# A change to a kernel

A Trainium2 kernel in raw Bass. Each change is traced through the code before it is run; then its result is given, and at the end why.

## The inputs

From the reference program:

~~~python
kernel_name = 'mk_seq_postln_d1_jaxref_r4_48e3b0'
~~~

The reference program's inputs, by name, type and shape:

~~~text
L0_attn_x: float32 [1, 2048, 512]
L0_attn_w_q: float32 [512, 512]
L0_attn_w_k: float32 [512, 512]
L0_attn_w_v: float32 [512, 512]
L0_attn_w_o: float32 [512, 512]
L0_ffn_w_gate: int8 [512, 2048]
L0_ffn_w_up: int8 [512, 2048]
L0_ffn_w_down: int8 [2048, 512]
L0_ffn_s_gate: float32 [2048]
L0_ffn_s_up: float32 [2048]
L0_ffn_s_down: float32 [512]
~~~

## The kernel

This version passes the check below. Parts that the changes do not touch are left out, as marked.

~~~python
from contextlib import ExitStack
import concourse.bass as bass
from concourse import mybir
ALU = mybir.AluOpType
ACT = mybir.ActivationFunctionType
AX_X = mybir.AxisListType.X
F32 = mybir.dt.float32
F32R = mybir.dt.float32r
BF16 = mybir.dt.bfloat16
I8 = mybir.dt.int8
I32 = mybir.dt.int32
P = 128
# ... lines 13 to 15 left out
HD = 32
KC = C // P
HG = P // HD
G = C // P
BLK = 512
NB = T // BLK
TB = BLK // P
QGRP = 128
SCALE = float(HD) ** -0.5
# ... lines 25 to 27 left out
MROW = 3 * HD
# ... lines 29 to 32 left out
def quantize_tile(dve, nc, raw, quant, sign, small, step, base, sign_done, nth, signs):
    nc.vector.tensor_reduce(small[:, 0:4], raw.rearrange("p (g c) -> p g c", c=QGRP), AX_X, ALU.add,
                            apply_absolute_value=True).then_inc(step, 1)
    dve.wait_ge(step, base + 1)
    nc.vector.tensor_scalar(small[:, 4:8], small[:, 0:4], 1.0 / QGRP, W_EPS, ALU.mult, ALU.max).then_inc(step, 1)
    dve.wait_ge(step, base + 2)
    nc.vector.tensor_scalar(small[:, 8:12], small[:, 4:8], 0.5, None, ALU.mult).then_inc(step, 1)
    dve.wait_ge(step, base + 3)
    dve.wait_ge(sign_done, nth)
    for g in range(C // QGRP):
        cols = slice(g * QGRP, (g + 1) * QGRP)
        last = nc.vector.tensor_scalar(quant[:, cols], quant[:, cols], small[:, 8 + g:9 + g], None, ALU.is_gt)
    last.then_inc(step, 1)
    dve.wait_ge(step, base + 4)
    for g in range(C // QGRP):
        cols = slice(g * QGRP, (g + 1) * QGRP)
        last = nc.vector.scalar_tensor_tensor(quant[:, cols], quant[:, cols], small[:, 4 + g:5 + g], sign[:, cols],
                                              ALU.mult, ALU.mult)
    last.then_inc(signs, 1)
def project_program(nc, x, w_qkv, w_o, rope, parts, v_all, wo_hi, wo_lo, ident, spare):
    NT = 3 * G
    NP = 2 * G + TB
    NR = 2 * G
    with ExitStack() as ctx:
        def sb(name, shape, dt):
            return ctx.enter_context(nc.sbuf_tensor("pj_" + name, shape, dt))
        def sem(name):
            return ctx.enter_context(nc.semaphore("pj_" + name))
# ... lines 61 to 70 left out
        turned = sb("turned", [P, 2, BLK], F32)
# ... lines 72 to 74 left out
        ps_t = ctx.enter_context(nc.psum_tensor("pj_ps_t", [P, KC, BLK], F32))
        ps_o = ctx.enter_context(nc.psum_tensor("pj_ps_o", [P, 4, BLK], F32))
        ident_zero, ident_ready, passed = sem("ident_zero"), sem("ident_ready"), sem("passed")
        w_loaded, w_sign, wo_sign = [sem(f"w_loaded{j}") for j in range(4)], sem("w_sign"), sem("wo_sign")
        w_step, w_signs, w_sub, w_ste = sem("w_step"), sem("w_signs"), sem("w_sub"), sem("w_ste")
        w_turned, w_hi_done, w_lo_done = sem("w_turned"), sem("w_hi_done"), sem("w_lo_done")
        wo_loaded, wo_step, wo_signs, wo_sub, wo_ste = (
            sem("wo_loaded"), sem("wo_step"), sem("wo_signs"), sem("wo_sub"), sem("wo_ste"))
        wo_turned, wo_hi_done, wo_lo_done = sem("wo_turned"), sem("wo_hi_done"), sem("wo_lo_done")
        x_loaded, rope_loaded = sem("x_loaded"), sem("rope_loaded")
        x_turned, x_hi_done, x_lo_done = sem("x_turned"), sem("x_hi_done"), sem("x_lo_done")
        prod_ready, prod_copied = sem("prod_ready"), sem("prod_copied")
        turn_done, cos_done, sin_done, rope_done = sem("turn_done"), sem("cos_done"), sem("sin_done"), sem("rope_done")
        split_hi, split_lo, stored = sem("split_hi"), sem("split_lo"), [sem(f"stored{i}") for i in range(4)]
# ... lines 89 to 91 left out
        def tiles(eng, first, then):
            def body(i, last):
                for j in range(4):
                    if not (last and j + LEAD >= 4):
                        first(i * 4 + (j + LEAD), (j + LEAD) % 4)
                    then(i * 4 + j, j)
            for n in range(LEAD):
                first(n, n)
# ... lines 100 to 102 left out
        with nc.Block() as block:
            @block.sync
            def _(sp):
# ... lines 106 to 109 left out
                for s in stored:
                    sp.sem_inc(s, 16)
# ... lines 112 to 120 left out
                def body(b, last):
                    for i in range(NR):
                        if i == 4 and not last:
# ... lines 124 to 127 left out
                    if not last:
# ... lines 129 to 139 left out
            def _(pool):
# ... lines 141 to 147 left out
                pool.sem_inc(w_ste, W4)
                pool.sem_inc(wo_ste, O1)
                pool.sem_inc(split_lo, O4)
                nc.gpsimd.memset(ident[:], 0.0).then_inc(ident_zero, 1)
                pool.wait_ge(ident_zero, 1)
                nc.gpsimd.affine_select(out=ident[:], in_=ident[:], compare_op=ALU.not_equal, fill=1.0, base=0,
# ... lines 154 to 157 left out
                with pool.Fori(0, NB) as b:
# ... lines 159 to 164 left out
                    for i in range(NR):
                        pool.wait_ge(prod_copied, b * NP + (O4 + i + 1))
                        pool.wait_ge(rope_done, b * NR + (i + 1))
                        nc.gpsimd.tensor_tensor(by_cos[:, i % 2, :], proj[:, i % 2, :], rope_t[:, 0, :],
                                                ALU.mult).then_inc(cos_done, 1)
# ... lines 170 to 173 left out
            def _(pe):
                pe.sem_inc(w_turned, W4)
                pe.sem_inc(x_turned, KC4)
                pe.sem_inc(wo_turned, O1)
                pe.wait_ge(ident_ready, 1)
                with pe.Fori(0, NT // 4) as i:
                    for j in range(4):
                        pe.wait_ge(w_ste, i * 4 + (W4 + j + 1))
                        pe.wait_ge(w_lo_done, i * 4 + (j + 1))
                        for k in range(KC):
                            last = nc.tensor.transpose(ps_t[:, j, k * P:(k + 1) * P],
                                                       w_q[:, j, 0, k * P:(k + 1) * P], ident[:])
                        last.then_inc(w_turned, 1)
                pe.wait_ge(w_lo_done, NT + W4)
                with pe.Fori(0, NB) as b:
                    pe.wait_ge(x_loaded, b * 16 + 16)
                    pe.wait_ge(wo_lo_done, b + O1)
                    for k in range(KC):
                        pe.wait_ge(x_lo_done, b * KC + (k + 1))
                        for t in range(TB):
                            last = nc.tensor.transpose(ps_t[:, k, t * P:(t + 1) * P],
                                                       x_nat[:, t, k * P:(k + 1) * P], ident[:])
                        last.then_inc(x_turned, 1)
                    for i in range(NP):
# ... lines 198 to 202 left out
                        for n, (w, m) in enumerate(terms):
                            for k in range(KC):
# ... lines 205 to 207 left out
                                if i < NR:
                                    lhs, rhs = w[:, i, k, :], m[:, k, :]
                                else:
                                    lhs, rhs = w[:, k, (i - NR) * P:(i - NR + 1) * P], m[:, 2 * G:3 * G, k, :]
                                last = nc.tensor.matmul(ps_o[:, i % 4, :], lhs, rhs,
                                                        start=(n == 0 and k == 0), stop=(n == 2 and k == KC - 1))
                        last.then_inc(prod_ready, 1)
                        if i == WO_AT:
                            pe.wait_ge(wo_ste, b + (O1 + 1))
                            for k in range(KC):
                                last = nc.tensor.transpose(ps_t[:, 0, k * P:(k + 1) * P],
                                                           w_q[:, 0, 0, k * P:(k + 1) * P], ident[:])
                            last.then_inc(wo_turned, 1)
            @block.scalar
            def _(act):
                act.sem_inc(prod_copied, O4)
# ... lines 224 to 228 left out
                def high_weights(n, j):
                    act.wait_ge(w_turned, n + (W4 + 1))
                    nc.scalar.activation(wt_hi[:, n, :, :], ps_t[:, j, :].rearrange("p (k c) -> p k c", c=P),
                                         ACT.Copy).then_inc(w_hi_done, 1)
                tiles(act, sign, high_weights)
                with act.Fori(0, NB) as b:
                    for k in range(KC):
                        act.wait_ge(x_turned, b * KC + (KC4 + k + 1))
                        nc.scalar.activation(xt_hi[:, k, :], ps_t[:, k, :], ACT.Copy).then_inc(x_hi_done, 1)
# ... lines 238 to 241 left out
                    def high(i):
                        act.wait_ge(rope_done, b * NR + (R2 + i + 1))
                        act.wait_ge(stored[i % 4], b * (16 * NR // 4) + 16 * (i // 4 + 1))
                        nc.scalar.activation(split[:, i % 4, 0, :], rotated[:, i % 2, :], ACT.Copy).then_inc(split_hi, 1)
                    for i in range(NP):
                        act.wait_ge(prod_ready, b * NP + (i + 1))
                        if i < NR:
                            act.wait_ge(rope_done, b * NR + (i + 1))
                            nc.scalar.activation(proj[:, i % 2, :], ps_o[:, i % 4, :],
                                                 ACT.Copy).then_inc(prod_copied, 1)
                        else:
                            nc.scalar.activation(v_all[:, b * TB + (i - NR), :], ps_o[:, i % 4, :],
                                                 ACT.Copy).then_inc(prod_copied, 1)
                        if 1 <= i <= NR:
                            high(i - 1)
                        if i == WO_AT + 1:
                            act.wait_ge(wo_turned, b + (O1 + 1))
                            nc.scalar.activation(wo_hi[:, b, :, :], ps_t[:, 0, :].rearrange("p (k c) -> p k c", c=P),
                                                 ACT.Copy).then_inc(wo_hi_done, 1)
            @block.vector
            def _(dve):
                dve.sem_inc(w_lo_done, W4)
                dve.sem_inc(wo_lo_done, O1)
                dve.sem_inc(x_lo_done, KC4)
                dve.sem_inc(rope_done, R2)
# ... lines 267 to 275 left out
                swap = [(r + HD // 2) % HD for r in range(HD)]
                with dve.Fori(0, NB) as b:
# ... lines 278 to 285 left out
                    for i in range(NR):
                        dve.wait_ge(prod_copied, b * NP + (O4 + i + 1))
                        dve.sem_inc(passed, 1)
                        nc.vector.stream_shuffle(turned[:, i % 2, :], proj[:, i % 2, :], swap).then_inc(turn_done, 1)
                        dve.wait_ge(turn_done, b * NR + (i + 1))
                        nc.vector.tensor_tensor(turned[:, i % 2, :], turned[:, i % 2, :], rope_t[:, 1, :],
                                                ALU.mult).then_inc(sin_done, 1)
                        dve.wait_ge(sin_done, b * NR + (i + 1))
                        dve.wait_ge(cos_done, b * NR + (i + 1))
                        if i >= 2:
                            dve.wait_ge(split_lo, b * NR + (O4 + i - 1))
                        nc.vector.tensor_tensor(rotated[:, i % 2, :], by_cos[:, i % 2, :], turned[:, i % 2, :],
                                                ALU.add).then_inc(rope_done, 1)
                        if i == WO_AT + 2:
                            dve.wait_ge(wo_hi_done, b + 1)
                            nc.vector.tensor_tensor(wo_lo[:, b, :, :], ps_t[:, 0, :].rearrange("p (k c) -> p k c", c=P),
                                                    wo_hi[:, b, :, :].bitcast(F32), ALU.subtract).then_inc(wo_lo_done, 1)
AU = [16 * (b + 1) for b in range(NB)]
# ... lines 304 to 353 stand in the diff
            return ctx.enter_context(nc.sbuf_tensor("at_" + name, shape, dt))
        def sem(name):
            return ctx.enter_context(nc.semaphore("at_" + name))
# ... lines 357 to 363 stand in the diff
        ones = sb("ones", [P, HD], F32)
        part_max = sb("part_max", [P, 2, TB * HG, NB], F32)
# ... lines 366 to 372 stand in the diff
        ps_y = ctx.enter_context(nc.psum_tensor("at_ps_y", [P, BLK], F32))
        ps_l = ctx.enter_context(nc.psum_tensor("at_ps_l", [P, BLK], F32))
        const_step, consts_ready, ones_rows = sem("const_step"), sem("consts_ready"), sem("ones_rows")
        q_loaded = [sem(f"q_loaded{b}") for b in range(NB)]
        k_loaded = [sem(f"k_loaded{b}") for b in range(NB)]
        v_loaded = [sem(f"v_loaded{b}") for b in range(NB)]
        unit_ready, unit_drained = sem("unit_ready"), sem("unit_drained")
        max_step, max_ready, max_turned, max_placed = (
# ... lines 381 to 388 stand in the diff
        def passes(eng, body):
            with eng.Fori(0, G - 1) as g:
                body(g, False)
            body(G - 1, True)
        def before(m):
            return PH + ORDINAL[m]
        with nc.Block() as block:
            @block.gpsimd
            def _(pool):
                nc.gpsimd.memset(tail[:], 0.0).then_inc(const_step, 1)
                nc.gpsimd.memset(strip[:], 0.0).then_inc(const_step, 1)
                pool.wait_ge(const_step, 2)
                for r in range(2):
                    nc.gpsimd.affine_select(out=tail[:], in_=tail[:], compare_op=ALU.not_equal, fill=1.0,
                                            base=-MROW - r, pattern=[[-2, HG]], channel_multiplier=1).then_inc(const_step, 1)
                    pool.wait_ge(const_step, 3 + r)
                nc.gpsimd.memset(turn_in[:], 0.0).then_inc(consts_ready, 1)
                nc.gpsimd.memset(ones[:], 1.0).then_inc(consts_ready, 1)
                nc.gpsimd.affine_select(out=strip[:], in_=strip[:], compare_op=ALU.is_ge, fill=LOWEST, base=BLK - P,
                                        pattern=[[-1, BLK]], channel_multiplier=1).then_inc(consts_ready, 1)
                def body(g, last):
# ... lines 410 to 422 stand in the diff
            @block.sync
            def _(sp):
                def load(stack, b, w, g, order, done):
                    for r, part in enumerate(order):
                        src = parts[w, g, b].rearrange("(j d) r t -> d j r t", d=HD)[:, :, part, :]
                        sp.dma_start(stack[r * HD:(r + 1) * HD].bitcast(F32), src).then_inc(done, 16)
                def load_q(g, b):
                    load(q_stack[:, b, :, :], b, 0, g, (0, 0, 1), q_loaded[b])
                def load_k(g, b):
                    load(k_stack[:, :, b * BLK:(b + 1) * BLK], b, 1, g, (0, 1, 0), k_loaded[b])
                def load_v(g, b):
                    sp.dma_start(v_grp[:, b * TB:(b + 1) * TB, :],
                                 v_all[:, b * TB:(b + 1) * TB, bass.ds(g * P, P)]).then_inc(v_loaded[b], 16)
                for b in range(NB):
                    load_q(0, b)
                    load_k(0, b)
# ... lines 439 to 454 stand in the diff
                    if len(ring) >= 2:
                        s, per, v = ring[-2]
                        pe.wait_ge(s, g * per + v)
                def unit(g, gq, m, u, drained):
                    j, qt, c = units(m)[u]
                    if u == 0:
                        pe.wait_ge(q_loaded[m], gq * LOADS + LOADS)
                    if u % (TB * HG) == 0:
                        pe.wait_ge(k_loaded[c], gq * LOADS + LOADS)
                    wait_bank(g)
                    w = BLK if c < m else (qt + 1) * P
                    nc.tensor.matmul(ps_m[:, len(ring) % 2, 0:w],
                                     q_stack[0:MROW, m, j, qt * P:(qt + 1) * P],
                                     k_stack[0:MROW, j, c * BLK:c * BLK + w], start=True, stop=True).then_inc(unit_ready, 1)
                    ring.append((unit_drained, NA, drained))
                def turn_maxima(g, m, n):
                    wait_bank(g)
                    pe.wait_ge(max_ready, g * NB + n)
                    for qt in range(TB):
                        last = nc.tensor.transpose(ps_m[:, len(ring) % 2, qt * P:(qt + 1) * P],
                                                   turn_in[:, m % 2, qt, :], ident[:])
                    last.then_inc(max_turned, 1)
                    ring.append((max_placed, NB, n))
                for m in range(PH):
                    for u in range(AU[m]):
                        unit(0, 0, m, u, (m * AU[0]) + u + 1)
                    turn_maxima(0, m, m + 1)
                pe.wait_ge(ones_rows, 2)
                def body(g, last):
                    del ring[:]
                    ring.extend([(unit_drained, NA, U0), (max_placed, NB, PH)])
                    drained = U0
                    for step in pass_order(last):
# ... lines 488 to 495 stand in the diff
                            lo = first_query(t)
                            for j in (2 * pair, 2 * pair + 1):
                                last_mm = nc.tensor.matmul(ps_s[:, j, lo:BLK], k_stack[:, j, i * P:(i + 1) * P],
                                                           q_stack[:, b, j, lo:BLK], start=True, stop=True)
# ... lines 500 to 521 stand in the diff
                            _, m, u = step
                            drained += 1
                            unit(g, g if m >= 2 else g + 1, m, u, drained)
                        elif kind == "turn":
                            turn_maxima(g, step[1], before(step[1]) + 1)
                passes(pe, body)
            @block.scalar
            def _(act):
                def place_maxima(g, m, n, r):
                    act.wait_ge(max_turned, g * NB + n)
# ... lines 532 to 538 stand in the diff
                place_maxima(0, 0, 1, AU[0])
                place_maxima(0, 1, 2, AU[0] + 1 + AU[1])
                def body(g, last):
                    r = 0
                    for step in pass_order(last):
                        if step[0] == "scores":
                            _, t, pair = step
# ... lines 546 to 560 stand in the diff
                            place_maxima(g, step[1], before(step[1]) + 1, r)
                            r += 1
                passes(act, body)
# ... lines 564 to 569 stand in the diff
                dve.wait_ge(consts_ready, 3)
                def drain_unit(g, m, u, r, drained, spilled):
                    j, qt, c = units(m)[u]
                    dve.wait_ge(unit_ready, g * NA + drained)
                    out = part_max[:, m % 2, qt * HG + j, c:c + 1]
                    if c < m:
                        nc.vector.tensor_reduce(out, ps_m[:, r % 2, :], AX_X, ALU.max).then_inc(unit_drained, 1)
                    else:
                        w = (qt + 1) * P
                        if len(spilled) >= 2:
                            dve.wait_ge(unit_drained, g * NA + spilled[-2])
                        dve.sem_inc(passed, 1)
                        nc.vector.tensor_tensor_reduce(spill[:, len(spilled) % 2, 0:w], ps_m[:, r % 2, 0:w],
                                                       strip[:, BLK - w:BLK], 1.0, LOWEST, ALU.add, ALU.max,
                                                       out).then_inc(unit_drained, 1)
                        spilled.append(drained)
                def finish_maxima(g, m, n, drained):
# ... lines 587 to 593 left out
                    to = turn_in[:, buf, :, MROW:MROW + 2 * HG].rearrange("p t (j r) -> p t j r", r=2)
                    hi = neg_max_hi[:, buf, :].bitcast(F32).rearrange("p (t j) -> p t j", j=HG)
                    nc.vector.tensor_copy(to[:, :, :, 0], hi)
                    nc.vector.tensor_tensor(to[:, :, :, 1], neg_max[:, buf, :].rearrange("p (t j) -> p t j", j=HG), hi,
                                            ALU.subtract).then_inc(max_ready, 1)
                spilled, drained = [], 0
                for m in range(PH):
                    for u in range(AU[m]):
                        drained += 1
                        drain_unit(0, m, u, drained - 1 + m, drained, spilled)
                    finish_maxima(0, m, m + 1, drained)
                def body(g, last):
                    r, drained, spilled = 0, U0, []
                    for step in pass_order(last):
                        kind = step[0]
                        if kind == "max":
                            drained += 1
                            drain_unit(g, step[1], step[2], r, drained, spilled)
                            r += 1
                        elif kind == "finish":
# ... lines 614 to 630 stand in the diff
    with ExitStack() as ctx:
        def sb(name, shape, dt):
            return ctx.enter_context(nc.sbuf_tensor("op_" + name, shape, dt))
        def sem(name):
            return ctx.enter_context(nc.semaphore("op_" + name))
        w_i8 = sb("w_i8", [P, 2, INTER // 4], I32)
        y_hi = sb("y_hi", [P, 2, KC, P], F32R)
        y_lo = sb("y_lo", [P, 2, KC, P], F32R)
        x_in = sb("x_in", [P, 2, C], F32)
        res = sb("res", [P, 2, C], F32)
        stats = sb("stats", [P, 2, 6], F32)
        mean_var = sb("mean_var", [P, 2, 2], F32)
        var_eps = sb("var_eps", [P, 2], F32)
        rstd = sb("rstd", [P, 2], F32)
        half = sb("half", [P, 1], F32)
        ps_o = ctx.enter_context(nc.psum_tensor("op_ps_o", [P, 2, C], F32))
        ffn_loaded, ffn_done = [sem("ffn_loaded0"), sem("ffn_loaded1")], sem("ffn_done")
        x_loaded = [sem("xin_loaded0"), sem("xin_loaded1")]
        half_set, passed = sem("half_set"), sem("passed")
        y_hi_done, y_lo_done, out_ready = sem("y_hi_done"), sem("y_lo_done"), sem("out_ready")
        res_done, stats_done, var_done, rstd_done, x1_done = (
            sem("res_done"), sem("stats_done"), sem("var_done"), sem("rstd_done"), sem("x1_done"))
        B2 = 2
        with nc.Block() as block:
            @block.sync
            def _(sp):
# ... lines 657 to 667 left out
            def _(pool):
# ... lines 669 to 675 left out
            def _(pe):
                pe.sem_inc(out_ready, B2)
                with pe.Fori(0, TT // 2) as i:
                    for j in range(2):
                        pe.wait_ge(res_done, i * 2 + (j + 1))
                        pe.wait_ge(y_hi_done, i * 2 + (j + 1))
                        for n, (y, w) in enumerate(((y_hi, wo_hi), (y_hi, wo_lo), (y_lo, wo_hi))):
                            if n == 2:
                                pe.wait_ge(y_lo_done, i * 2 + (j + 1))
                            for k in range(KC):
                                last = nc.tensor.matmul(ps_o[:, j, :], y[:, j, k, :], w[:, :, k, :],
                                                        start=(n == 0 and k == 0), stop=(n == 2 and k == KC - 1))
                        last.then_inc(out_ready, 1)
            @block.scalar
            def _(act):
                act.sem_inc(ffn_done, B2)
                with act.Fori(0, NCH // 2) as i:
                    for j in range(2):
                        act.wait_ge(out_ready, i * 2 + (j + 1))
                        nc.scalar.activation(y_hi[:, j, :, :], y_all[:, :, bass.ds((i * 2 + j) * P, P)],
                                             ACT.Copy).then_inc(y_hi_done, 1)
                        act.wait_ge(ffn_loaded[j], i * 16 + 16)
                        nc.scalar.activation(w_ffn_sb[:, i * 2 + j, :], w_i8[:, j, :].bitcast(I8), ACT.Copy).then_inc(ffn_done, 1)
                for t in range(NCH, TT):
                    act.wait_ge(out_ready, t + 1)
                    nc.scalar.activation(y_hi[:, t % 2, :, :], y_all[:, :, t * P:(t + 1) * P],
                                         ACT.Copy).then_inc(y_hi_done, 1)
            @block.vector
            def _(dve):
                dve.sem_inc(res_done, B2)
                dve.sem_inc(x1_done, B2)
                with dve.Fori(0, TT // 2) as i:
# ... lines 708 to 711 left out
                    for j in range(2):
# ... lines 713 to 720 left out
                        dve.sem_inc(passed, 1)
# ... lines 722 to 725 left out
                    for j in range(2):
                        dve.wait_ge(rstd_done, i * 2 + (j + 1))
                        nc.vector.tensor_scalar(x1_all[:, i * 2 + j, :], res[:, j, :], mean_var[:, j, 0:1], rstd[:, j:j + 1],
                                                ALU.subtract, ALU.mult).then_inc(x1_done, 1)
def ffn_program(nc, scales, s_down, out, x1_all, w_ffn_sb, ident, spare, x1t_hi, x1t_lo):
    with ExitStack() as ctx:
        def sb(name, shape, dt):
            return ctx.enter_context(nc.sbuf_tensor("ff_" + name, shape, dt))
        def sem(name):
            return ctx.enter_context(nc.semaphore("ff_" + name))
# ... lines 736 to 751 left out
        ps_gu = ctx.enter_context(nc.psum_tensor("ff_ps_gu", [P, 2, 2, BLK], F32))
        ps_d = ctx.enter_context(nc.psum_tensor("ff_ps_d", [P, TB, C], F32))
        consts_loaded, half_set, passed = sem("consts_loaded"), sem("half_set2"), sem("passed")
        blk_loaded, x1_turned, x1_hi_done, x1_lo_done = (
            sem("blk_loaded"), sem("x1_turned"), sem("x1_hi_done"), sem("x1_lo_done"))
        gate_ready, up_ready, gate_done, fuse_done, fuse_hi_done, fuse_lo_done, down_done = (
            sem("gate_ready"), sem("up_ready"), sem("gate_done"), sem("fuse_done"), sem("fuse_hi_done"),
            sem("fuse_lo_done"), sem("down_done"))
        z_scaled, z_done, stats_done, var_done, rstd_done, result_done, stored = (
            sem("z_scaled"), sem("z_done"), sem("stats_done2"), sem("var_done2"), sem("rstd_done2"),
            sem("result_done"), [sem(f"stored{t}") for t in range(TB)])
# ... lines 763 to 770 left out
        with nc.Block() as block:
            @block.sync
            def _(sp):
                for t in range(TB):
                    sp.sem_inc(stored[t], 16)
                sp.dma_start(s_gu[:], scales).then_inc(consts_loaded, 16)
                sp.dma_start(s_dn[:], s_down.unsqueeze(0).to_broadcast([P, C])).then_inc(consts_loaded, 16)
# ... lines 778 to 790 left out
            def _(pool):
                pool.sem_inc(fuse_lo_done, B2)
                nc.gpsimd.memset(half[:], -0.5).then_inc(half_set, 1)
                pool.wait_ge(half_set, 1)
                def invert(n):
                    pool.wait_ge(var_done, n)
                    nc.gpsimd.tensor_tensor(rstd[:], var_eps[:], half[:], ALU.pow).then_inc(rstd_done, 1)
                def body(b, first):
                    for o in range(NO):
# ... lines 800 to 803 left out
                        if o == NORM_AT[2] and not first:
                            invert(b)
                blocks(pool, body)
                invert(NB)
            @block.tensor
            def _(pe):
                pe.sem_inc(down_done, B2)
                def down(o, base):
                    pe.wait_ge(fuse_hi_done, base + (o + 1))
                    for n, f in enumerate((fuse_hi, fuse_lo)):
                        if n == 1:
                            pe.wait_ge(fuse_lo_done, base + (B2 + o + 1))
                        for t in range(TB):
                            last = nc.tensor.matmul(ps_d[:, t, :], f[:, o % 2, t * P:(t + 1) * P], w_down[:, o, :],
                                                    start=(o == 0 and n == 0), stop=(o == NO - 1 and n == 1))
                    last.then_inc(down_done, 1)
                def body(b, first):
                    pe.wait_ge(blk_loaded, b * 16 + 16)
                    for k in range(KC):
                        if not first:
                            pe.wait_ge((gate_done, fuse_done)[k // 2], b * NO + (k % 2 + 1))
                        for t in range(TB):
                            last = nc.tensor.transpose(ps_gu[:, k // 2, k % 2, t * P:(t + 1) * P],
                                                       x1_blk[:, t, k * P:(k + 1) * P], ident[:])
                        last.then_inc(x1_turned, 1)
                    if not first:
                        down(NO - 1, b * NO - NO)
                    for o in range(NO):
                        for s, (w, ready, free) in enumerate(((w_gate, gate_ready, gate_done), (w_up, up_ready, fuse_done))):
# ... lines 833 to 835 left out
                            for n, m in enumerate((x1t_hi, x1t_lo)):
                                for k in range(KC):
                                    if o == 0 and s == 0:
                                        pe.wait_ge((x1_hi_done, x1_lo_done)[n], b * KC + (k + 1))
                                    last = nc.tensor.matmul(ps_gu[:, s, o % 2, :], w[:, k, o * P:(o + 1) * P], m[:, k, :],
                                                            start=(n == 0 and k == 0), stop=(n == 1 and k == KC - 1))
                            last.then_inc(ready, 1)
# ... lines 843 to 849 left out
            def _(act):
                act.sem_inc(gate_done, B2)
                act.wait_ge(consts_loaded, 32)
                def body(b, first):
                    for k in range(KC):
                        act.wait_ge(x1_turned, b * KC + (k + 1))
                        nc.scalar.activation(x1t_hi[:, k, :], ps_gu[:, k // 2, k % 2, :], ACT.Copy).then_inc(x1_hi_done, 1)
                    for o in range(NO):
                        act.wait_ge(gate_ready, b * NO + (o + 1))
                        act.wait_ge(fuse_done, b * NO + (o + 1))
                        nc.scalar.activation(gate[:, o % 2, :], ps_gu[:, 0, o % 2, :], ACT.Silu,
                                             scale=s_gu[:, 0, o:o + 1]).then_inc(gate_done, 1)
                        act.wait_ge(fuse_done, b * NO + (B2 + o + 1))
                        act.wait_ge(down_done, b * NO + (o + 1))
                        nc.scalar.activation(fuse_hi[:, o % 2, :], fuse[:, o % 2, :], ACT.Copy).then_inc(fuse_hi_done, 1)
                blocks(act, body)
            @block.vector
            def _(dve):
                dve.sem_inc(z_scaled, TB)
                dve.sem_inc(fuse_done, B2)
                dve.wait_ge(consts_loaded, 32)
                def scale_down(n):
# ... lines 872 to 874 left out
                    for t in range(TB):
                        nc.vector.tensor_tensor(z[:, t, :], ps_d[:, t, :], s_dn[:], ALU.mult).then_inc(z_scaled, 1)
# ... lines 877 to 882 left out
                def aggregate(n):
                    dve.wait_ge(stats_done, n * (2 * TB) + TB)
                    dve.sem_inc(passed, 1)
# ... lines 886 to 889 left out
                def normalise(n, t):
# ... lines 891 to 894 left out
                    nc.vector.tensor_scalar(result[:, t, :], z[:, t, :], mean_var[:, t, 0:1], rstd[:, t:t + 1],
                                            ALU.subtract, ALU.mult).then_inc(result_done, 1)
                def body(b, first):
# ... lines 898 to 901 left out
                    if not first:
                        scale_down(b - 1)
                    for o in range(NO):
# ... lines 905 to 907 left out
                        nc.vector.scalar_tensor_tensor(fuse[:, o % 2, :], ps_gu[:, 1, o % 2, :], s_gu[:, 1, o:o + 1],
                                                       gate[:, o % 2, :], ALU.mult, ALU.mult).then_inc(fuse_done, 1)
                        if not first:
                            for at, step in zip(NORM_AT, (add_residual, statistics, None, normalise)):
                                if at <= o < at + TB and step:
                                    step(b - 1, o - at)
# ... lines 914 to 923 left out
def build(nc, x, w_qkv, w_o, rope, w_ffn, scales, s_down, out):
    xt = x.rearrange("(t p) c -> t p c", p=P)
    with ExitStack() as ctx:
        def sb(name, shape, dt):
            return ctx.enter_context(nc.sbuf_tensor(name, shape, dt))
        ident = sb("ident", [P, P], F32)
        y_all = sb("y_all", [P, G, T], F32)
        parts = nc.dram_tensor("parts", (2, G, NB, P, 2, BLK), F32, kind="Internal").ap()
# ... lines 932 to 942 left out
def kernel(**inputs):
# ... lines 944 to 948 left out
    inv_freq = np.float32(1) / np.power(np.float32(10000), np.arange(HD // 2, dtype=np.float32) / np.float32(HD // 2))
# ... lines 950 to 952 left out
    rope = np.tile(rope, (HG, 1, 1))
# ... lines 954 to 967 left out
    args = {n: nc.dram_tensor(n, a.shape, mybir.dt.from_np(a.dtype), kind="ExternalInput").ap() for n, a in arrays.items()}
    out = nc.dram_tensor("out", (T, C), F32, kind="ExternalOutput").ap()
# ... lines 970 to 972 left out
~~~

## The check

Each version is built for the chip and then run in the instruction-level simulator with its race detector on. The run must end, and the outputs must be finite and agree with the reference within bounds. A version can fail by a data race, a semaphore race, a deadlock, NaN or inf, wrong values, a read of memory that it has not written, or a refusal by the build. The simulator fills memory that was never written with NaN and refuses most reads of bytes that still belong to an earlier tile. The race detector takes semaphore waits and drains, with what follows from them, as order. Queue order serves between TensorE's matmuls and transposes, except in the row-tile case below; on another engine it does not order a compute instruction's write after an earlier compute instruction's read, whatever the distance. It also counts as data races, when nothing orders them, two engines on one PSUM bank and 32-partition quadrant, reads included; two matmuls from different row tiles of one tiling mode into one bank and quadrant; and two Pool instructions in which different Q7 cores both read or both write the same 16 partitions, the cores being counted from each operand's start partition. A wait on an engine's compute instruction covers its earlier compute instructions. Most reads of SBUF or PSUM bytes last written under another tensor's name are refused, padding included.

## Change 1, to the kernel above

~~~diff
--- before.py
+++ after.py
@@ -304,50 +304,110 @@
 KT = [TB * (b + 1) for b in range(NB)]
 NA, NK = sum(AU), sum(KT)
 CUM_K = [sum(KT[:b]) for b in range(NB + 1)]
-SPREAD = [(2, 1.3, 10.8), (3, 11.2, 22.8), (0, 30.5, 34.0), (1, 34.5, 39.4)]
-ORDINAL = {m: n for n, (m, _, _) in enumerate(SPREAD)}
+RING = 4
+LAG = 2
+MAXIMA = (2, 3, 0, 1)
+ORDINAL = {m: n for n, m in enumerate(MAXIMA)}
 def units(b):
     return [(j, qt, c) for c in range(b + 1) for qt in range(TB) for j in range(HG)]
-def block_of(t):
-    b = max(b for b in range(NB) if CUM_K[b] <= t)
-    return b, t - CUM_K[b]
+def block_tiles(b):
+    full, diagonal = KT[b] - TB, TB
+    return sorted(range(KT[b]), key=lambda i: i if i < full else (i - full + 0.5) * full / diagonal - 0.5 if full else i)
+TILES = [(b, i) for b in range(NB) for i in block_tiles(b)]
+DIAGONAL = [i >= KT[b] - TB for b, i in TILES]
+LAST_USE = {c: max(t for t, (b, i) in enumerate(TILES) if i // TB == c) for c in range(NB)}
+FIRST_USE = {c: min(t for t, (b, i) in enumerate(TILES) if i // TB == c) for c in range(NB)}
 def first_query(t):
-    b, i = block_of(t)
+    b, i = TILES[t]
     return max(0, i - (KT[b] - TB)) * P
+def masks_until(t):
+    return 2 * sum(DIAGONAL[:t + 1])
 def pass_order(last):
-    base, marks = [], []
-    for t in range(NK + 1):
+    SIGNAL = 0.2
+    keys = []
+    for t in range(NK + LAG):
         if t < NK:
-            width = 1 - first_query(t) / BLK
-            base += [(("scores", t, 0), t, 0.4 * width), (("scores", t, 1), t, 0.4 * width)]
-        if t:
-            b, i = block_of(t - 1)
-            width = 1 - first_query(t - 1) / BLK
-            base += [(("sums", t - 1), t, width), (("values", t - 1), t, width)]
-            if i == KT[b] - 1:
-                base.append((("copy", b), t, 0))
-    between = []
-    for m, start, end in SPREAD:
-        if last and m < 2:
+            keys += [("scores", t, 0), ("scores", t, 1)]
+        if t >= LAG:
+            keys += [("sums", t - LAG), ("values", t - LAG)]
+            if t - LAG + 1 in CUM_K:
+                keys += [("copy", TILES[t - LAG][0])]
+    maxima = []
+    for m in MAXIMA[:2] if last else MAXIMA:
+        maxima += [("max", m, u) for u in range(AU[m])] + [("turn", m)]
+    order = []
+    pe = act = vector = 0.0
+    bank = [0.0, 0.0]
+    at = {("placed", 0): 0.0, ("placed", 1): 0.0, ("loaded", 2, 0): 0.0, ("loaded", 3, 0): 5.0}
+    later = []
+    while keys or maxima:
+        ready = {}
+        if keys:
+            kind, t = keys[0][:2]
+            w = 1 - first_query(t) / BLK if kind != "copy" else 0
+            need = []
+            if kind == "scores":
+                if t:
+                    need.append(at["exp", t - 1, keys[0][2]])
+                if t in CUM_K:
+                    need.append(at.get(("placed", TILES[t][0]), 1e9))
+            elif kind == "sums":
+                need.append(at["exp", t, 1] + (0.6 if DIAGONAL[t] else 0))
+                if t in CUM_K and t:
+                    need.append(at["turned"])
+            ready["keys"] = max([pe] + [n + SIGNAL for n in need])
+        if maxima:
+            step = maxima[0]
+            if step[0] == "turn":
+                need = [at["max_ready"]]
+            else:
+                m, c = step[1], units(step[1])[step[2]][2]
+                need = [at.get(("loaded", m, c if m < 2 else 0), 1e9)]
+            ready["maxima"] = max([pe, bank[0] + SIGNAL] + [n + SIGNAL for n in need])
+        if "maxima" in ready and ready["maxima"] <= ready.get("keys", 1e9):
+            pe = ready["maxima"]
+            maxima.pop(0)
+            order.append(step)
+            if step[0] == "turn":
+                pe += 0.5
+                act = max(act, pe + SIGNAL) + 1.8
+                at["placed", step[1]] = act
+                bank = [bank[1], act]
+            else:
+                m, u = step[1:]
+                while later and later[0][0] <= vector:
+                    vector += 0.8
+                    order.insert(-1, later.pop(0)[1])
+                j, qt, c = units(m)[u]
+                w = 1 if c < m else (qt + 1) / TB
+                pe += 0.02 + 0.21 * w
+                vector = max(vector, pe + SIGNAL) + (0.62 if c < m else 0.12 + 0.53 * w)
+                bank = [bank[1], vector]
+                if u == AU[m] - 1:
+                    vector += 0.6
+                    at["max_ready"] = vector
+                    order.append(("finish", m))
             continue
-        for u in range(AU[m]):
-            between.append((start + (end - start) * u / (AU[m] - 1), ("max", m, u)))
-        between += [(end + 0.01, ("finish", m)), (end + 0.45, ("turn", m))]
-    for b in range(NB):
-        for k in range(TB):
-            between.append((CUM_K[b + 1] + 0.8 + 0.35 * k, ("invert", b, k)))
-        between.append((CUM_K[b + 1] + 2.3, ("scale", b)))
-    between.sort(key=lambda e: e[0])
-    order, spent, total = [], {}, {}
-    for _, t, w in base:
-        total[t] = total.get(t, 0) + w
-    for step, t, w in base:
-        at = t + spent.get(t, 0) / total[t]
-        while between and between[0][0] <= at:
-            order.append(between.pop(0)[1])
+        pe = ready["keys"]
+        step = keys.pop(0)
         order.append(step)
-        spent[t] = spent.get(t, 0) + w
-    return order + [step for _, step in between]
+        if step[0] == "scores":
+            pe += 0.43 * w
+            act = max(act, pe + SIGNAL) + 0.05 + 0.85 * w
+            at["exp", t, step[2]] = act
+        elif step[0] == "copy":
+            vector = max(vector, pe + SIGNAL) + 0.6
+            act = max(act, pe + SIGNAL) + 0.5
+            at["turned"] = max(vector, act)
+            later += [(vector + 0.7, ("invert", step[1])), (vector + 1.4, ("scale", step[1]))]
+        else:
+            pe += 0.17 + 0.86 * w
+            if step[0] == "values":
+                for c in range(2):
+                    if t == LAST_USE[c]:
+                        at["loaded", c, c] = pe + 5.0
+                        at["loaded", 1 - c, c] = pe + 5.0
+    return order + [step for _, step in later]
 def attention_program(nc, parts, y_all, v_all, ident):
     with ExitStack() as ctx:
         def sb(name, shape, dt):
@@ -357,7 +417,7 @@
         k_stack = sb("k_stack", [P, HG, T], F32R)
         q_stack = sb("q_stack", [P, NB, HG, BLK], F32R)
         v_grp = sb("v_grp", [P, T // P, P], F32)
-        probs = sb("probs", [P, 2, HG, BLK], F32)
+        probs = sb("probs", [P, RING, HG, BLK], F32)
         tail = sb("tail", [P, HG], F32)
         strip = sb("strip", [P, BLK], F32)
         spill = sb("spill", [P, 2, BLK], BF16)
@@ -366,7 +426,9 @@
         neg_max = sb("neg_max", [P, 2, TB * HG], F32)
         neg_max_hi = sb("neg_max_hi", [P, 2, TB * HG], F32R)
         turn_in = sb("turn_in", [P, 2, TB, P], F32)
-        row_sums = sb("row_sums", [P, 2, BLK], F32)
+        sums_t = sb("sums_t", [P, BLK], F32)
+        inv_t = sb("inv_t", [P, BLK // HD], F32)
+        inv_sum = sb("inv_sum", [P, BLK], F32)
         y_raw = sb("y_raw", [P, 2, BLK], F32)
         ps_m = ctx.enter_context(nc.psum_tensor("at_ps_m", [P, 2, BLK], F32))
         ps_s = ctx.enter_context(nc.psum_tensor("at_ps_s", [P, HG, BLK], F32))
@@ -381,8 +443,9 @@
             sem("max_step"), sem("max_ready"), sem("max_turned"), sem("max_placed"))
         scores_ready, exp_done, masked, values_done = (
             sem("scores_ready"), sem("exp_done"), sem("masked"), sem("values_done"))
-        sums_copied, inverted, scaled, passed = sem("sums_copied"), sem("inverted"), sem("scaled"), sem("passed")
-        V2, C1 = 2, 1
+        y_copied, sums_turned, inverted, scaled, passed = (
+            sem("y_copied"), sem("sums_turned"), sem("inverted"), sem("scaled"), sem("passed"))
+        VR, C1 = RING, 1
         LOADS = 16 * 3
         U0 = AU[0] + AU[1]
         PH = 2
@@ -410,13 +473,12 @@
                     for step in pass_order(last):
                         if step[0] == "scores":
                             _, t, pair = step
-                            b, i = block_of(t)
-                            if i < KT[b] - TB:
+                            if not DIAGONAL[t]:
                                 continue
                             pool.wait_ge(exp_done, g * (2 * NK) + (2 * t + pair + 1))
                             pool.sem_inc(passed, 1)
                             lo = first_query(t)
-                            tri = probs[:, t % 2, 2 * pair:2 * pair + 2, lo:lo + P]
+                            tri = probs[:, t % RING, 2 * pair:2 * pair + 2, lo:lo + P]
                             nc.gpsimd.affine_select(out=tri, in_=tri, compare_op=ALU.is_ge, fill=0.0, base=0,
                                                     pattern=[[0, 2], [1, P]], channel_multiplier=-1).then_inc(masked, 1)
                 passes(pool, body)
@@ -439,16 +501,16 @@
                     load_v(0, b)
                 with sp.Fori(0, G - 1) as g:
                     for b in range(NB - 1):
-                        sp.wait_ge(values_done, g * NK + (V2 + CUM_K[b + 1]))
+                        sp.wait_ge(values_done, g * NK + (VR + CUM_K[b + 1]))
                         load_q(g + 1, b)
                     for b in range(NB):
-                        sp.wait_ge(values_done, g * NK + (V2 + CUM_K[NB - 1] + (b + 1) * TB))
+                        sp.wait_ge(values_done, g * NK + (VR + LAST_USE[b] + 1))
                         load_k(g + 1, b)
                         load_v(g + 1, b)
                     load_q(g + 1, NB - 1)
             @block.tensor
             def _(pe):
-                pe.sem_inc(values_done, V2)
+                pe.sem_inc(values_done, VR)
                 pe.wait_ge(consts_ready, 3)
                 ring = []
                 def wait_bank(g):
@@ -488,8 +550,8 @@
                         kind = step[0]
                         if kind == "scores":
                             _, t, pair = step
-                            b, i = block_of(t)
-                            if i == 0 and pair == 0:
+                            b, i = TILES[t]
+                            if t in CUM_K and pair == 0:
                                 pe.wait_ge(max_placed, g * NB + (b + 1))
                             if t >= 1:
                                 pe.wait_ge(exp_done, g * (2 * NK) + (2 * (t - 1) + pair + 1))
@@ -500,22 +562,26 @@
                             last_mm.then_inc(scores_ready, 1)
                         elif kind in ("sums", "values"):
                             t = step[1]
-                            b, i = block_of(t)
+                            b, i = TILES[t]
+                            first, final = t in CUM_K, t + 1 in CUM_K
                             if kind == "sums":
-                                if i == 0:
-                                    pe.wait_ge(sums_copied, g * NB + (C1 + b))
-                                if i >= KT[b] - TB:
-                                    pe.wait_ge(masked, g * (2 * TB * NB) + 2 * (TB * b + i - (KT[b] - TB) + 1))
+                                if first:
+                                    pe.wait_ge(sums_turned, g * NB + (C1 + b))
+                                if DIAGONAL[t]:
+                                    pe.wait_ge(masked, g * (2 * TB * NB) + masks_until(t))
                                 else:
                                     pe.wait_ge(exp_done, g * (2 * NK) + 2 * (t + 1))
-                            elif b == NB - 1 and i % TB == 0 or i == 0:
-                                pe.wait_ge(v_loaded[i // TB], g * 16 + 16)
+                            else:
+                                if first:
+                                    pe.wait_ge(y_copied, g * NB + (C1 + b))
+                                if t == FIRST_USE[i // TB]:
+                                    pe.wait_ge(v_loaded[i // TB], g * 16 + 16)
                             lo = first_query(t)
                             for j in range(HG):
                                 rows = slice(j * HD, (j + 1) * HD)
                                 to, lhs = (ps_l, ones[:, :]) if kind == "sums" else (ps_y, v_grp[:, i, rows])
-                                last_mm = nc.tensor.matmul(to[rows, lo:BLK], lhs, probs[:, t % 2, j, lo:BLK],
-                                                           start=(i == 0), stop=(i == KT[b] - 1))
+                                last_mm = nc.tensor.matmul(to[rows, lo:BLK], lhs, probs[:, t % RING, j, lo:BLK],
+                                                           start=first, stop=final)
                             if kind == "values":
                                 last_mm.then_inc(values_done, 1)
                         elif kind == "max":
@@ -532,7 +598,7 @@
                     nc.scalar.activation(q_stack[MROW:P, m, :, :],
                                          ps_m[MROW:P, r % 2, :].unsqueeze(1).to_broadcast([P - MROW, HG, BLK]),
                                          ACT.Copy).then_inc(max_placed, 1)
-                act.sem_inc(sums_copied, C1)
+                act.sem_inc(y_copied, C1)
                 act.wait_ge(const_step, 4)
                 nc.scalar.activation(k_stack[MROW:P, 2:4, :], tail[MROW:P, 2:4].unsqueeze(2).to_broadcast([P - MROW, 2, T]),
                                      ACT.Copy).then_inc(ones_rows, 1)
@@ -546,15 +612,14 @@
                             lo = first_query(t)
                             act.wait_ge(scores_ready, g * (2 * NK) + (2 * t + pair + 1))
                             act.wait_ge(values_done, g * NK + (t + 1))
-                            nc.scalar.activation(probs[:, t % 2, 2 * pair:2 * pair + 2, lo:BLK],
+                            nc.scalar.activation(probs[:, t % RING, 2 * pair:2 * pair + 2, lo:BLK],
                                                  ps_s[:, 2 * pair:2 * pair + 2, lo:BLK], ACT.Exp,
                                                  scale=SCALE).then_inc(exp_done, 1)
                         elif step[0] == "copy":
                             b = step[1]
-                            act.wait_ge(values_done, g * NK + (V2 + CUM_K[b + 1]))
+                            act.wait_ge(values_done, g * NK + (VR + CUM_K[b + 1]))
                             act.wait_ge(scaled, g * NB + (b + 1))
-                            nc.scalar.activation(row_sums[:, b % 2, :], ps_l[:], ACT.Copy)
-                            nc.scalar.activation(y_raw[:, b % 2, :], ps_y[:], ACT.Copy).then_inc(sums_copied, 1)
+                            nc.scalar.activation(y_raw[:, b % 2, :], ps_y[:], ACT.Copy).then_inc(y_copied, 1)
                         elif step[0] == "max":
                             r += 1
                         elif step[0] == "turn":
@@ -564,6 +629,7 @@
             @block.vector
             def _(dve):
                 dve.sem_inc(scaled, 2)
+                dve.sem_inc(sums_turned, C1)
                 dve.wait_ge(const_step, 4)
                 nc.vector.tensor_copy(k_stack[MROW:P, 0:2, :],
                                       tail[MROW:P, 0:2].unsqueeze(2).to_broadcast([P - MROW, 2, T])).then_inc(ones_rows, 1)
@@ -614,17 +680,23 @@
                             finish_maxima(g, step[1], before(step[1]) + 1, drained)
                         elif kind == "turn":
                             r += 1
+                        elif kind == "copy":
+                            dve.wait_ge(values_done, g * NK + (VR + CUM_K[step[1] + 1]))
+                            nc.vector.transpose(sums_t[:], ps_l[:]).then_inc(sums_turned, 1)
                         elif kind == "invert":
-                            _, b, k = step
-                            cols = slice(k * P, (k + 1) * P)
-                            if k == 0:
-                                dve.wait_ge(sums_copied, g * NB + (C1 + b + 1))
-                            nc.vector.reciprocal(row_sums[:, b % 2, cols], row_sums[:, b % 2, cols]).then_inc(inverted, 1)
+                            b = step[1]
+                            dve.wait_ge(sums_turned, g * NB + (C1 + b + 1))
+                            nc.vector.reciprocal(inv_t[:], sums_t[:].rearrange("p (k c) -> p k c", c=HD)[:, :, 0]
+                                                 ).then_inc(inverted, 1)
+                            dve.wait_ge(inverted, g * (2 * NB) + (2 * b + 1))
+                            nc.vector.transpose(inv_sum[:], inv_t[:].unsqueeze(2).to_broadcast([P, BLK // HD, HD])
+                                                ).then_inc(inverted, 1)
                         elif kind == "scale":
                             b = step[1]
-                            dve.wait_ge(inverted, g * (NB * TB) + (b + 1) * TB)
+                            dve.wait_ge(y_copied, g * NB + (C1 + b + 1))
+                            dve.wait_ge(inverted, g * (2 * NB) + 2 * (b + 1))
                             nc.vector.tensor_tensor(y_all[:, g, b * BLK:(b + 1) * BLK], y_raw[:, b % 2, :],
-                                                    row_sums[:, b % 2, :], ALU.mult).then_inc(scaled, 1)
+                                                    inv_sum[:], ALU.mult).then_inc(scaled, 1)
                 passes(dve, body)
 def output_program(nc, x, wo_hi, wo_lo, w_ffn, y_all, x1_all, w_ffn_sb):
     TT = T // P
~~~

### Trace

**Step 1. Hunks in order.**
- Scheduling: `SPREAD` is replaced by `RING = 4`, `LAG = 2` and `MAXIMA`. `block_tiles` and `TILES` interleave diagonal tiles. `DIAGONAL`, `LAST_USE`, `FIRST_USE` and `masks_until` are new, and `pass_order` becomes a greedy timing model.
- Buffers: `probs` goes from 2 to 4 slots. `row_sums` is removed. `sums_t`, `inv_t` and `inv_sum` are added, each single-buffered.
- Semaphores: `sums_copied` becomes `y_copied` (ACT) and `sums_turned` (Vector). `V2` becomes `VR = 4`.
- Pool: mask slot `t % RING`, test `DIAGONAL[t]`.
- SP: thresholds use `VR` and `LAST_USE`.
- PE: block from `TILES`; the first sums wait on `sums_turned`, the first values on `y_copied`; new mask and V waits.
- ACT: only `ps_y` is copied. `y_raw` still has two slots.
- Vector: "copy" transposes `ps_l` to `sums_t`; "invert" is a reciprocal plus a transpose back; "scale" reads `inv_sum`.

**Step 2. Constants and tile order.** `small[:, 0:4]` holds C/128 groups, so C = 512 and G = 4. `MAXIMA` names four blocks, so NB = 4. KT = 4, 8, 12, 16; CUM_K = 0, 4, 12, 24, 40; NK = 40; AU = 16, 32, 48, 64.
Block 1 sorts to 0,4,1,5,2,6,3,7. Block 2 sorts to 0,8,1,2,9,3,4,10,5,6,11,7. Block 3 sorts to 0,1,12,2,3,4,13,5,6,7,14,8,9,10,15,11. Every block opens with i = 0 and `lo` = 0, so `start=first` covers all 512 columns of the bank.

**Step 3. Does the four-slot ring hold?** Exp of tile t waits `values_done >= g*NK + (t+1)`. With 4 seeded, t = 4 needs 5, so values of tile 0 are done. At g = 1, t = 0 it needs 41, which is 37 values (tiles 0 to 36); slot 0 was last used by tile 36. PE issues scores t before values t-2, and exp t needs only values t-4, so no cycle forms. `ps_s` is guarded by exp t-1; at t = 0 of the next pass, sums 39 has already waited `exp_done` for 80 of that pass.

**Step 4. Masks.** Each diagonal tile adds two increments, one per pair: 32 a pass, matching `g * (2 * TB * NB)`. At t = 5 (i = 4), `masks_until` is 2·5 = 10. Pool waited for both exps first, so `masked` covers the whole tile.

**Step 5. Are K and V reloaded too early?** LAST_USE is 28, 33, 39, 38 for c = 0 to 3. The values of those tiles follow every score that reads chunk c, and also every m = 3 unit, since `max_placed` gates t = 24. FIRST_USE is 0, 5, 13, 26, where `v_loaded[i // TB]` is awaited. Units of m = 0 and 1 for g+1 wait on `k_loaded` themselves.

**Step 6. PSUM handover.** `ps_l` and `ps_y` are one bank each. Vector and ACT wait `VR + CUM_K[b+1]`, which covers the last sums too, as they come earlier on PE. Sums of block b wait `sums_turned >= g*NB + 1 + b`, so block b-1 has been turned. The values wait is the same with `y_copied`. No bank is shared between readers.

**Step 7. Transpose arithmetic.** The Trainium skill's VectorE page gives 32×32 independent blocks. All 32 rows of a head in `ps_l` are equal, so `sums_t[32j+a, 32k]` is the sum for query 32k+a. The broadcast transpose back gives row c, column 32k+a the inverse for that query. The algebra is right. The second transpose pairs a 2-D output with a 3-D input; the printed lines do not settle the builder's view of it.

**Step 8. Does invert b always precede copy b+1?** `sums_t` has one buffer, so it must. The only places that release `later` are `while later and later[0][0] <= vector:` inside the "max" branch, and the final `return order + [... later]`.
In a pass with `last=False`, m = 0 and 1 units wait for `loaded`, set at values 28 plus 5, so max steps remain after copy 2 (emitted after values 23) and invert 2 can be released before copy 3.
In the last pass `MAXIMA[:2]` leaves only m = 2 and 3. Scores at t = 24 need `("placed", 3)`; until it is set their readiness is 1e9, so all 112 units and both turns are emitted before `("scores", 24, 0)`. Copy 2 comes after values 23, in iteration t = 25. From there `maxima` is empty and nothing pops `later`.
The tail is therefore copy 2, …, copy 3, invert 2, scale 2, invert 3, scale 3.

**Step 9. What Vector does with that tail (g = 3).** Copy 2 writes `sums_t`. Copy 3 waits `values_done` for 40 and overwrites `sums_t` with block 3's sums; the two writes are ordered through PE, whose block 3 sums waited on `sums_turned`. Next, invert 2 runs `dve.wait_ge(sums_turned, g * NB + (C1 + b + 1))`, i.e. 12 + 4 = 16. The seed, twelve earlier turns and copies 0 to 2 already give 16; copy 3 makes 17. So this wait covers copy 2 and not copy 3.
The next instruction, `nc.vector.reciprocal(inv_t[:], sums_t...)`, reads the bytes copy 3 is writing, immediately behind it on the same queue. Does queue order cover it? The VectorE page says the DRAIN does not make a same-engine read-after-write safe without a semaphore. The check counts waits and explicit drains as order, and neither stands between them. That is an unordered write and read of `sums_t`.
Even if the write were complete, block 2 of the last group would be divided by block 3's sums.

**Step 10. Remaining places.** `inv_t` and `inv_sum` at invert 3: scale 2 waited on `inverted` for the earlier transpose, and the wait on invert 3's own reciprocal covers scale 2. A hang in the tail? Vector's copy 3 does not need ACT, and ACT's copy 3 needs no scale later than scale 1, so none. `probs` grows 16 KiB; the SBUF total cannot be formed from the printed lines.

**Step 11. Weighing.** The disorder in the last pass is certain, fixed when the order is built. It gives two faults: the unordered access to `sums_t`, and behind it block 2's wrong divisor. The race detector should meet the access when the reciprocal runs, before outputs are compared. The forecast is a data race, with wrong values as the alternative should queue order be credited.

Verdict before the run: it fails with a data race (chance of passing: 4 in 100).

### Result

The version failed with a data race.

~~~text
RaceCondition: Single-core race (core 0)
READ(at_sums_t) without proper synchronization with prior op WRITE(at_sums_t) which is DVE instruction #1323, but this READ is only synchronized with DVE instructions through #1322.
Prior Instruction I-6566 : DVE StreamTranspose wait:S[at_values_done]>=164 out=[dt.float32@at_sums_t_set:[[512, 128], [1, 512]]] in=[dt.float32@at_ps_l_set:[[512, 128], [1, 512]]]  update:S[at_sums_turned]++1
Current Instruction I-6568 : DVE Reciprocal wait:S[at_sums_turned]>=16 out=[dt.float32@at_inv_t_set:[[16, 128], [1, 16]]] in=[dt.float32@at_sums_t_set:[[512, 128], [32, 16]]]  update:S[at_inverted]++1
~~~

## Trying a fix

Steps 8 and 9 found it: prior I-6566 (`at_values_done` >= 164) is copy 3 of g = 3, and current I-6568 (`at_sums_turned` >= 16) is invert 2, emitted behind it. The repair places a block's pending `invert` and `scale` before the next `copy`.

~~~diff
--- before.py
+++ after.py
@@ -391,4 +391,7 @@
         pe = ready["keys"]
         step = keys.pop(0)
+        while later and (step[0] == "copy" or (not maxima and later[0][0] <= pe)):
+            vector += 0.8
+            order.append(later.pop(0)[1])
         order.append(step)
         if step[0] == "scores":
~~~

Every `copy` now empties `later` first, so `invert` b has read `sums_t` and waited on `inverted` before copy b+1 overwrites it. The wait for 16 then precedes the seventeenth increment. Counts and buffers are unchanged. `scale` b needs only ACT's earlier copy b, so the single order gains no cycle. The remaining risk is wrong values, or a later fault in the last group that the stop concealed; a pass is expected. Chance of passing: 89 in 100.

The patched version passed the check.

The run confirms that the emission order was the fault and that builder and check accept the rest; the patched version was not run on a chip. The patch cures the fault and keeps the single `sums_t`. The flush before each `copy` fixes the order whatever the modelled times are. The arm `not maxima and later[0][0] <= pe` was not tested alone.

## Why change 1 failed

The rule comes from the check and the message: queue order on Vector does not order a read after an earlier write. The VectorE page likewise denies same-engine read-after-write safety without a semaphore. Before the change, `row_sums` had two slots, ACT's copy waited on `scaled`, and `between` was released as tiles passed, in the last pass too. A chip would be harmed: by program order block 2's sums in the single `sums_t` are overwritten before being inverted.

The trace in hindsight. The forecast was right, and steps 8 and 9 decided it. Step 8 has one slip, "m = 0 and 1 units wait for `loaded`, set at values 28 plus 5": that holds for chunk 0, but the chunk 1 units of m = 1 wait for `LAST_USE[1]`, 33. The conclusion there stands. In step 10, "Vector's copy 3 does not need ACT" is too strong: its wait on `values_done` needs ACT's exps and, through the `y_copied` wait of block 3's first values, ACT's copy 2. Neither waits for copy 3 or anything behind it in Vector's tail, so the conclusion that no hang forms stands.

Step 7 left the 2-D output with a 3-D input open, and step 10 the SBUF total; the simulator's run to g = 3 shows that the build accepted both. Step 9's second fault, block 2 divided by block 3's sums, was not reached in the failing run; the patched version lacks it.

To carry over. When a generated order releases deferred reads of a single buffer only as a side effect of another kind of step, check a pass in which that kind runs out early. Count whether the reader's semaphore value still covers the latest write emitted before it, and ask whether that write is the one the reader is meant to see; a higher count alone would order the read but leave it the wrong block's data.
